# Ordering of the token-tile loads against logits in the dispatch stage's sync-engine pipeline

A Trainium2 kernel in raw Bass, reviewed for correctness before it was run.

## The reference

~~~python
import numpy as np
import jax
import jax.numpy as jnp
def _softmax(x, axis=-1):
    return jax.nn.softmax(x, axis=axis)
def _gelu(x):
    return jax.nn.gelu(x, approximate=True)
def _silu(x):
    return jax.nn.silu(x)
def _sigmoid(x):
    return jax.nn.sigmoid(x)
def _layernorm(x, axis=-1, eps=1e-05):
    m = jnp.mean(x, axis=axis, keepdims=True)
    v = jnp.var(x, axis=axis, keepdims=True)
    return (x - m) / jnp.sqrt(v + eps)
def _scatter_add(tgt, idx, src, axis=0):
    return tgt.at[idx].add(src)
def _segment_sum(src, seg, n):
    return jax.ops.segment_sum(src, seg, n)
kernel_name = 'mk_seq_preln_d1_jaxref_r8_9fd931'
def setup_inputs(seed: int=0):
    np.random.seed(seed)
    _w = jnp.asarray
    def _L0_attn_setup():
        import jax, jax.numpy as jnp
        import numpy as np
        N_EMBD = 128
        N_HEAD = 16
        HEAD_DIM = N_EMBD // N_HEAD
        KV_RANK = 32
        Q_RANK = 64
        ROPE_DIM = 32
        B, T = (2, 256)
        EPS = 1e-06
        def _rope_tables(T, dim):
            inv_freq = 1.0 / 10000.0 ** (np.arange(0, dim, 2, dtype=np.float32) / dim)
            t = np.arange(T, dtype=np.float32)
            freqs = np.outer(t, inv_freq)
            emb = np.concatenate([freqs, freqs], -1)
            return (jnp.asarray(np.cos(emb)), jnp.asarray(np.sin(emb)))
        def _apply_rope(x, cos, sin):
            d2 = x.shape[-1] // 2
            x1, x2 = (x[..., :d2], x[..., d2:])
            rot = jnp.concatenate([-x2, x1], axis=-1)
            return x * cos[None, None, :, :] + rot * sin[None, None, :, :]
        key = jax.random.key(seed)
        ks = jax.random.split(key, 10)
        def w(k, fan_in, fan_out):
            return jax.random.normal(k, (fan_in, fan_out), dtype=jnp.float32) * fan_in ** (-0.5)
        return {'x': jax.random.normal(ks[0], (B, T, N_EMBD), dtype=jnp.float32), 'W_kv': w(ks[1], N_EMBD, KV_RANK), 'g_kv': jnp.ones((KV_RANK,), dtype=jnp.float32), 'W_kdec': w(ks[2], KV_RANK, N_HEAD * HEAD_DIM), 'W_vdec': w(ks[3], KV_RANK, N_HEAD * HEAD_DIM), 'W_q': w(ks[4], N_EMBD, Q_RANK), 'W_qdec': w(ks[5], Q_RANK, N_HEAD * HEAD_DIM), 'W_krope': w(ks[6], N_EMBD, N_HEAD * ROPE_DIM), 'W_qrope': w(ks[7], Q_RANK, N_HEAD * ROPE_DIM), 'W_o': w(ks[8], N_HEAD * HEAD_DIM, N_EMBD)}
    _L0_attn_in = _L0_attn_setup()
    def _L0_ffn_setup():
        import jax, jax.numpy as jnp
        import numpy as np
        T, Z, D_DIM = (8, 256, 128)
        N_EXP, P_SLOT, H = (64, 32, 128)
        LN_EPS = 1e-05
        key = jax.random.key(seed)
        k = jax.random.split(key, 5)
        s = 0.02
        return {'x': jax.random.normal(k[0], (T, Z, D_DIM), dtype=jnp.float32), 'phi_w': jax.random.normal(k[1], (N_EXP * P_SLOT, D_DIM), dtype=jnp.float32) * s, 'phi_b': jax.random.normal(k[2], (N_EXP * P_SLOT,), dtype=jnp.float32) * s, 'expert_w': jax.random.normal(k[3], (N_EXP, D_DIM, H), dtype=jnp.float32) * s, 'expert_b': jax.random.normal(k[4], (N_EXP, H), dtype=jnp.float32) * s}
    _L0_ffn_in = _L0_ffn_setup()
    _d = {'L0_attn_x': _L0_attn_in['x'], 'L0_attn_W_kv': _L0_attn_in['W_kv'], 'L0_attn_g_kv': _L0_attn_in['g_kv'], 'L0_attn_W_kdec': _L0_attn_in['W_kdec'], 'L0_attn_W_vdec': _L0_attn_in['W_vdec'], 'L0_attn_W_q': _L0_attn_in['W_q'], 'L0_attn_W_qdec': _L0_attn_in['W_qdec'], 'L0_attn_W_krope': _L0_attn_in['W_krope'], 'L0_attn_W_qrope': _L0_attn_in['W_qrope'], 'L0_attn_W_o': _L0_attn_in['W_o'], 'L0_ffn_phi_w': _L0_ffn_in['phi_w'], 'L0_ffn_phi_b': _L0_ffn_in['phi_b'], 'L0_ffn_expert_w': _L0_ffn_in['expert_w'], 'L0_ffn_expert_b': _L0_ffn_in['expert_b']}
    _x0 = _d['L0_attn_x']
    _d['L0_attn_x'] = jax.random.normal(jax.random.fold_in(jax.random.key(seed), 1), (16, 256, 128), dtype=_x0.dtype)
    del _x0
    return _d
def reference(L0_attn_x, L0_attn_W_kv, L0_attn_g_kv, L0_attn_W_kdec, L0_attn_W_vdec, L0_attn_W_q, L0_attn_W_qdec, L0_attn_W_krope, L0_attn_W_qrope, L0_attn_W_o, L0_ffn_phi_w, L0_ffn_phi_b, L0_ffn_expert_w, L0_ffn_expert_b):
    def _L0_attn_ref(x, W_kv, g_kv, W_kdec, W_vdec, W_q, W_qdec, W_krope, W_qrope, W_o):
        import jax, jax.numpy as jnp
        import numpy as np
        N_EMBD = 128
        N_HEAD = 16
        HEAD_DIM = N_EMBD // N_HEAD
        KV_RANK = 32
        Q_RANK = 64
        ROPE_DIM = 32
        B, T = (2, 256)
        EPS = 1e-06
        def _rope_tables(T, dim):
            inv_freq = 1.0 / 10000.0 ** (np.arange(0, dim, 2, dtype=np.float32) / dim)
            t = np.arange(T, dtype=np.float32)
            freqs = np.outer(t, inv_freq)
            emb = np.concatenate([freqs, freqs], -1)
            return (jnp.asarray(np.cos(emb)), jnp.asarray(np.sin(emb)))
        def _apply_rope(x, cos, sin):
            d2 = x.shape[-1] // 2
            x1, x2 = (x[..., :d2], x[..., d2:])
            rot = jnp.concatenate([-x2, x1], axis=-1)
            return x * cos[None, None, :, :] + rot * sin[None, None, :, :]
        Bx, Tx, C = x.shape
        kv_c = x @ W_kv
        kv_c = kv_c * jax.lax.rsqrt(jnp.mean(kv_c * kv_c, axis=-1, keepdims=True) + EPS) * g_kv
        q_c = x @ W_q
        def heads(y, d):
            return y.reshape(Bx, Tx, N_HEAD, d).transpose(0, 2, 1, 3)
        k_content = heads(kv_c @ W_kdec, HEAD_DIM)
        v = heads(kv_c @ W_vdec, HEAD_DIM)
        q_content = heads(q_c @ W_qdec, HEAD_DIM)
        k_rope = heads(x @ W_krope, ROPE_DIM)
        q_rope = heads(q_c @ W_qrope, ROPE_DIM)
        cos, sin = _rope_tables(Tx, ROPE_DIM)
        q_rope = _apply_rope(q_rope, cos, sin)
        k_rope = _apply_rope(k_rope, cos, sin)
        q = jnp.concatenate([q_content, q_rope], axis=-1)
        k = jnp.concatenate([k_content, k_rope], axis=-1)
        scale = 1.0 / jnp.sqrt(jnp.float32(q.shape[-1]))
        scores = jnp.einsum('bhqd,bhkd->bhqk', q, k) * scale
        causal = jnp.tril(jnp.ones((Tx, Tx), dtype=bool))
        scores = jnp.where(causal[None, None], scores, jnp.float32(-jnp.inf))
        attn = jax.nn.softmax(scores, axis=-1)
        out = jnp.einsum('bhqk,bhkd->bhqd', attn, v)
        out = out.transpose(0, 2, 1, 3).reshape(Bx, Tx, N_HEAD * HEAD_DIM)
        return out @ W_o
    def _L0_ffn_ref(x, phi_w, phi_b, expert_w, expert_b):
        import jax, jax.numpy as jnp
        import numpy as np
        T, Z, D_DIM = (8, 256, 128)
        N_EXP, P_SLOT, H = (64, 32, 128)
        LN_EPS = 1e-05
        t, z, d = x.shape
        n = expert_w.shape[0]
        p = phi_w.shape[0] // n
        logits = (jnp.einsum('tzd,ed->tze', x, phi_w) + phi_b).reshape(t, z, n, p)
        D = jax.nn.softmax(logits, axis=3)
        C = jax.nn.softmax(logits, axis=2)
        X_tilde = jnp.einsum('tznp,tzd->npd', D, x)
        X_tilde = jnp.clip(X_tilde, -33000.0, 65000.0)
        mu = jnp.mean(X_tilde, axis=-1, keepdims=True)
        var = jnp.mean(jnp.square(X_tilde - mu), axis=-1, keepdims=True)
        X_tilde = (X_tilde - mu) * jax.lax.rsqrt(var + LN_EPS)
        X_tilde = jnp.tanh(X_tilde)
        Y_tilde = jnp.einsum('npd,ndH->npH', X_tilde, expert_w) + expert_b[:, None, :]
        Y = jnp.einsum('tznp,npH->tzH', C, Y_tilde)
        return Y
    x = L0_attn_x
    x = x + _L0_attn_ref(_layernorm(x, axis=-1), L0_attn_W_kv, L0_attn_g_kv, L0_attn_W_kdec, L0_attn_W_vdec, L0_attn_W_q, L0_attn_W_qdec, L0_attn_W_krope, L0_attn_W_qrope, L0_attn_W_o)
    x = x + _L0_ffn_ref(_layernorm(x, axis=-1), L0_ffn_phi_w, L0_ffn_phi_b, L0_ffn_expert_w, L0_ffn_expert_b)
    return x
_drawn_inputs = setup_inputs
def setup_inputs(seed=0):
    import zlib
    import numpy as np
    out = dict(_drawn_inputs(seed))
    spreads = {'L0_attn_g_kv': (1.0, 0.2)}
    factors = {'L0_ffn_phi_b': 38.371}
    for name, (base, spread) in spreads.items():
        noise = np.random.default_rng([zlib.crc32(name.encode()), seed]).standard_normal(out[name].shape)
        drawn = base * np.exp(spread * noise) if base else spread * noise
        out[name] = jnp.asarray(drawn.astype(out[name].dtype))
    for name, factor in factors.items():
        out[name] = (out[name] * factor).astype(out[name].dtype)
    return out
~~~

## The kernel before

This version failed with a data race:

~~~text
RaceCondition: Single-core race (core 0)
WRITE(xth0) without proper synchronization with prior op READ(xth0) which is PE instruction #4279, but this WRITE is only synchronized with PE instructions through #4272. The current op is SDMA packets on HWDGE queue of SP (qSPDynamicHW) engines 0,1,2,3,4,5,6,7,8,9,10,11,12,13,14,15 (#647 on engine 0).
Prior Instruction I-5278 :  PE Matmult out=[dt.float32@lg_set+512:[[2048, 128], [1, 512]]] in=[dt.float32r@phT_l_set+512:[[2048, 128], [1, 512]], dt.float32r@xth0_set:[[128, 128], [1, 128]]] start_tensor_calc=False stop_tensor_calc=False tile_size=(128, 128) tile_position=(0, 0) 
Current Instruction I-4156 :  SP DMACopy out=[dt.float32@xth0_set:[[128, 128], [1, 128]]] in=[dt.float32@xT2h_set:R[SP_tmp_4154][[4096, 128], [1, 128]]] queue=qSPDynamicHW mode=Copy oob_is_err=True cce_op=AluOpType.bypass single_packet=False ant_dge_precooked=False  update:S[d_in0]+=16
~~~

Parts that the change does not touch are left out, as marked.

~~~python
import concourse.bass as bass
from concourse import mybir
from contextlib import ExitStack
F32 = mybir.dt.float32
F32R = mybir.dt.float32r
BF16 = mybir.dt.bfloat16
F16 = mybir.dt.float16
ALU = mybir.AluOpType
ACT = mybir.ActivationFunctionType
AX = mybir.AxisListType
BATCH, T, D = 16, 256, 128
HEADS, HD, ROPE = 16, 8, 32
QR, KVR = 64, 32
SCALE = float(HD + ROPE) ** -0.5
GROUPS, PER = 4, 4
EXPERTS, SLOTS = 64, 32
NS = EXPERTS * SLOTS
HALF, HALF_E = NS // 2, EXPERTS // 2
TILES = BATCH * T // 128
LN_EPS, RMS_EPS = 1e-5, 1e-6
CLIP_LOW, CLIP_HIGH = -33000.0, 65000.0
UNITS = 9
STACKED = 16 * 30
PLACES = [{(0, 1): 0, (0, 0): 1, (1, 1): 2}, {(0, 0): 0, (1, 1): 1, (0, 1): 2}]
CHUNK = 512
STEPS = BATCH * T // CHUNK
NCH = NS // 128
# ... lines 28 to 58 left out
def layer_kernel(nc, x, w_qkv, w_k, w_q, w_kcv, w_qc, g_kv, w_o, phi_t, phi_b, exp_w, exp_b,
                 c_ident, c_rope, c_mask, c_ones, c_same, c_dshift, c_cshift, c_expert,
                 content_d, max_d, out):
    with ExitStack() as stack:
        def sb(name, shape, dt=F32):
            return stack.enter_context(nc.sbuf_tensor(name, shape, dt))
# ... lines 65 to 78 left out
def attention(nc, x, w_qkv, w_k, w_q, w_kcv, w_qc, g_kv, w_o, c_ident, c_rope, c_mask,
              c_ones, content_d, max_d, x2, xn2, xT2h, xT2l, ident):
    with ExitStack() as stack:
        def sb(name, shape, dt=F32):
            return stack.enter_context(nc.sbuf_tensor(name, shape, dt))
        def pb(name, shape, dt=F32):
            return stack.enter_context(nc.psum_tensor(name, shape, dt))
        def sem(name):
            return stack.enter_context(nc.semaphore(name))
# ... lines 88 to 162 left out
        LOADS = 19
# ... lines 164 to 549 left out
                                    h = PER * j + g
                                    w = ones[:, g, :] if den else \
                                        vp[:, 1 - par, i, 32 * h:32 * h + 32]
                                    at = 128 * PLACES[j % 2][i, q]
                                    to = T * den + 128 * q
                                    ins = pe.matmul(
                                        acc[32 * j:32 * j + 32, to:to + 128], w,
                                        pt[:, g % 2, j, at:at + 128],
                                        start=(g == 0 and i == q == den == 0),
                                        stop=(g == 3 and i == q), skip_group_check=True)
                        ins.then_inc(pv_done, 1)
                    if cur:
                        wait(pe, xTl_ready, k + 1)
                        wait(pe, lT_ready, k + 1)
                        project(0)
                        project(1)
                    if prev:
                        wait(pe, mp_ready, k)
                        wait(pe, xT2_read, k - 1)
                        for i in range(2):
                            ins = pe.transpose(misc[0:32, 64 * i:64 * i + 64].bitcast(F16),
                                               mp[:, i].rearrange("p a h -> p (a h)"),
                                               ident16[:, :])
                        ins.then_inc(mT_ps, 1)
                    if cur:
                        for n in range(2, UNITS):
                            project(n)
                    if prev:
                        wait(pe, m_in, 16 * k)
                        for u in range(4):
                            keys_by_queries(u)
                        wait(pe, v_ready, k)
                        wait(pe, out_ready, k - 1)
                        weigh(0)
                        for g in range(1, 3):
                            keys_by_queries(2 * g + 2)
                            keys_by_queries(2 * g + 3)
                            weigh(g)
                        weigh(3)
                    if cur:
                        wait(pe, stack_in[par], STACKED * (pair + 1))
                        queries_by_keys(0)
                    if prev:
                        wait(pe, out_ready, k)
                        wait(pe, mT_ready, k)
                        for i in range(2):
                            ins = pe.matmul(misc[:, 128 * i:128 * i + 128],
                                            outT[:, 128 * i:128 * i + 128], wo[:, :],
                                            start=True, stop=True)
                        ins.then_inc(y_ps, 1)
                    if cur:
                        queries_by_keys(1)
                        wait(pe, x2_ready, k)
                        for i in range(2):
                            ins = pe.matmul(misc[:, 128 * i:128 * i + 128], lT[:, 2 + i, :],
                                            wkcv[:, 1, :], start=True, stop=True)
                        ins.then_inc(v_ps, 1)
                    if nxt:
                        wait(pe, xn_ready, k + 2)
                        wait(pe, v_ready, k + 1)
                        for i in range(2):
                            ins = pe.transpose(misc[:, 128 * i:128 * i + 128], xn[:, i, :],
                                               ident[:, :])
                        ins.then_inc(xT_ps, 1)
                    if cur:
                        queries_by_keys(2)
                    if nxt:
                        wait(pe, xT_ready, k + 2)
                        wait(pe, lat_read, k + 1)
                        for i in range(2):
                            ins = pe.matmul(misc[:, 96 * i:96 * i + 96],
                                            xT[:, 128 * i:128 * i + 128], wqkv[:, :],
                                            start=True, stop=True)
                        ins.then_inc(lat_ps, 1)
                    if cur:
                        for u in range(3, 6):
                            queries_by_keys(u)
                    if nxt:
                        wait(pe, lst_ready, k + 2)
                        for a in range(2):
                            for i in range(2):
                                ins = pe.transpose(
                                    misc[:, 256 * a + 128 * i:256 * a + 128 * i + 128],
                                    lst[:, i, 128 * a:128 * a + 128].bitcast(F32), ident[:, :])
                        ins.then_inc(lT_ps, 1)
                    if cur:
                        for u in range(6, 8):
                            queries_by_keys(u)
                    if prev:
                        wait(pe, xn2_ready, k)
                        if nxt:
                            wait(pe, lT_ready, k + 2)
                        elif cur:
                            wait(pe, v_ready, k + 1)
                        for i in range(2):
                            ins = pe.transpose(misc[:, 128 * i:128 * i + 128], xn2s[:, i, :],
                                               ident[:, :])
                        ins.then_inc(xT2_ps, 1)
                steps(pe, step)
                pe.wait_ge(xT2_done, BATCH)
def dispatch(nc, phi_t, phi_b, exp_w, exp_b, c_dshift, c_expert, xn2, xT2h, xT2l, ident, phT_h,
             phT_l, mcT, yt):
    with ExitStack() as stack:
        def sb(name, shape, dt=F32):
            return stack.enter_context(nc.sbuf_tensor(name, shape, dt))
        def pb(name, shape, dt=F32):
            return stack.enter_context(nc.psum_tensor(name, shape, dt))
        def sem(name):
            return stack.enter_context(nc.semaphore(name))
        ew = sb("ew", [128, EXPERTS, D])
        eb = sb("eb", [EXPERTS, D])
        e_rows = sb("e_rows", [EXPERTS, NCH, 128])
        xth = [sb(f"xth{i}", [128, 128], F32R) for i in range(4)]
        xtl = [sb(f"xtl{i}", [128, 128], F32R) for i in range(4)]
        xd = [sb(f"xd{i}", [128, D]) for i in range(4)]
        raw = sb("raw", [128, HALF])
        bias = sb("bias", [128, NS], BF16)
        braw, brest = sb("braw", [128, NCH]), sb("brest", [128, NCH])
        bpart = sb("bpart", [128, 3, NCH], BF16)
        ones_b = sb("ones_b", [128, 128], BF16)
        shift = sb("shift", [3 * HALF_E, HALF], F32R)
        identb = sb("identb_d", [128, 128], BF16)
        md = sb("md", [128, HALF_E])
        mdp = sb("mdp", [128, 3, HALF_E], F32R)
        mdT = sb("mdT", [3 * HALF_E, 2, 128], F32R)
        mc = sb("mc", [128, TILES, SLOTS])
        mc2, mcm, resc = sb("mc2", [128, SLOTS]), sb("mcm", [128, 2, SLOTS]), sb("resc", [128, SLOTS])
        mcp = sb("mcp", [128, 3, SLOTS], BF16)
        e = sb("e", [128, 4, HALF])
        den, rden = sb("den_d", [128, HALF_E]), sb("rden_d", [128, 2, HALF_E])
        xs = sb("xs", [128, NS])
        th = sb("th", [128, 2, 4, D])
        thT = sb("thT", [128, 2, 4, 128])
        st, mo = sb("st_d", [128, 4, 6]), sb("mo_d", [128, 4, 2])
        sv, power = sb("sv_d", [128, 2, 4]), sb("power_d", [128, 4])
        sr, nb = sb("sr_d", [128, 2, 4]), sb("nb_d", [128, 2, 4])
        lg = pb("lg", [128, 2, HALF])
        xacc = pb("xacc", [128, HALF])
        tp = pb("tp", [128, 2, 512])
        loaded, ew_in, filled, cast, setup_done = (sem("d_loaded"), sem("ew_in"), sem("d_filled"),
                                                   sem("d_cast"), sem("d_setup"))
        d_in = [sem(f"d_in{i}") for i in range(4)]
        xd_in = [sem(f"xd_in{i}") for i in range(4)]
        b_in, bpart_ready, bias_in = sem("b_in"), sem("bpart_ready"), sem("bias_in")
        lg_done, md_ready, mc_read, md_ps, mdT_ready = (sem("lg_done"), sem("md_ready"),
                                                        sem("mc_read"), sem("md_ps"),
                                                        sem("mdT_ready"))
        mcm_ready, passed = sem("mcm_ready"), sem("d_passed")
        mcp_ready, mc_ps, mcT_ready = sem("mcp_ready"), sem("mc_ps"), sem("mcT_ready")
        shifted, exp_done, den_ready, scaled, summed = (sem("shifted"), sem("d_exp"),
                                                        sem("den_ready"), sem("scaled"),
                                                        sem("summed"))
        xs_ready = sem("xs_ready")
        c_set, c_md, c_mc, c_den, c_ex = (sem("d_chain_setup"), sem("d_chain_md"),
                                          sem("d_chain_mc"), sem("d_chain_den"),
                                          sem("d_chain_ex"))
        sv_ready, sr_ready = sem("sv_ready"), sem("sr_ready")
        x_ps, sx_ready, th_ready, th_ps, thT_ready, y_ps, y_ready = (
            sem("x_ps"), sem("sx_ready"), sem("th_ready"), sem("th_ps"), sem("thT_ready"),
            sem("d_y_ps"), sem("d_y_ready"))
        def steps(eng, step):
            def rounds(u):
                return [None if not 0 <= u - lag < 2 * TILES else int(u - lag >= TILES)
                        for lag in (0, 1, 3)]
            for rnd in range(2):
                for r in range(4):
                    step(rnd, 0, r, *rounds(TILES * rnd + r))
                with eng.Fori(1, TILES // 4) as quad:
                    for r in range(4):
                        step(rnd, quad, r, rnd, rnd, rnd)
            for r in range(3):
                step(2, 0, r, *rounds(2 * TILES + r))
        with nc.Block() as block:
            @block.sync
            def _(sp):
                sp.dma_start(braw[:, :], phi_b.rearrange("(s c) -> s c", c=NCH)).then_inc(b_in, 16)
                sp.dma_start(xs[:, :], phi_t).then_inc(loaded, 16)
                sp.dma_start(raw[0:96, :], c_dshift).then_inc(loaded, 16)
                sp.dma_start(eb[:, :], exp_b).then_inc(ew_in, 16)
                sp.dma_start(e_rows[:, :, :], c_expert).then_inc(ew_in, 16)
                sp.wait_ge(filled, 1)
                for i in range(3):
                    sp.wait_ge(bpart_ready, i + 1)
                    sp.dma_start(bias[32 * i:32 * i + 1, :].rearrange("a (s c) -> a s c", c=NCH),
                                 bpart[:, i, :]).then_inc(bias_in, 16)
                def step(rnd, quad, r, make, shifts, use):
                    t = 4 * quad + r
                    u = TILES * rnd + t
                    wait(sp, summed, u - 4)
                    if make is not None:
                        at = bass.ds(128 * t, 128)
                        for dst, src in ((xth[r][:, :], xT2h[:, at]), (xtl[r][:, :], xT2l[:, at])):
                            sp.dma_start(dst.bitcast(F32), src.bitcast(F32)).then_inc(d_in[r], 16)
                    if shifts is not None:
                        at = bass.ds(t - 1 + TILES * (rnd - shifts), 1)
                        sp.dma_start(xd[(r - 1) % 4][:, :], xn2[:, at, :]
                                     .rearrange("p a d -> p (a d)")).then_inc(xd_in[(r - 1) % 4], 16)
                    if isinstance(quad, int) and rnd == 0 and r == 3:
                        sp.dma_start(ew[:, :, :], exp_w.rearrange("n d h -> d n h")
                                     ).then_inc(ew_in, 16)
                steps(sp, step)
            @block.gpsimd
            def _(pool):
                for n, (place, value) in enumerate(((bias[:, :], 0.0), (ones_b[:, :], 1.0),
                                                    (mdp[:, 2, :].bitcast(F32), 0.0),
                                                    (power[:, :], -0.5))):
                    pool.memset(place, value).then_inc(filled, 1)
                    pool.wait_ge(filled, n + 1)
                cmc = Chain(pool, c_mc)
                def step(rnd, quad, r, make, shifts, use):
                    t = 4 * quad + r
                    u = TILES * rnd + t
                    if shifts is not None:
                        wait(pool, den_ready, u)
                        w = e[:, (r - 1) % 4, :].rearrange("p (n s) -> p n s", s=SLOTS)
                        pool.tensor_tensor(w, w, rden[:, (r - 1) % 2, :].unsqueeze(2)
                                           .broadcast_to([128, HALF_E, SLOTS]),
                                           ALU.mult).then_inc(scaled, 1)
                    if make == 1:
                        cmc.start(t)
                        wait(pool, mcm_ready, t + 1)
                        wait(pool, mc_ps, t)
                        wait(pool, mcp_ready, t)
                        link = cmc.link
                        settle(pool, passed)
                        link(pool.tensor_copy(mcp[:, 0, :], mcm[:, r % 2, :]))
                        link(pool.tensor_tensor(resc[:, :], mcm[:, r % 2, :], mcp[:, 0, :],
                                                ALU.subtract))
                        settle(pool, passed)
                        link(pool.tensor_copy(mcp[:, 1, :], resc[:, :]))
                        pool.tensor_tensor(mcp[:, 2, :], resc[:, :], mcp[:, 1, :],
                                           ALU.subtract).then_inc(mcp_ready, 1)
                steps(pool, step)
                for g in range(4):
                    pool.wait_ge(sv_ready, g + 1)
                    pool.tensor_tensor(sr[:, g % 2, :], sv[:, g % 2, :], power[:, :],
                                       ALU.pow).then_inc(sr_ready, 1)
            @block.scalar
            def _(act):
                act.wait_ge(loaded, 32)
                act.activation(phT_h[:, :], xs[:, :], ACT.Copy).then_inc(cast, 1)
                act.activation(shift[:, :], raw[0:96, :], ACT.Copy).then_inc(cast, 1)
                act.activation(identb[:, :], ident[:, :], ACT.Copy).then_inc(cast, 1)
                def step(rnd, quad, r, make, shifts, use):
                    t = 4 * quad + r
                    u = TILES * rnd + t
                    if shifts is not None:
                        b = (r - 1) % 2
                        wait(act, md_ps, u)
                        wait(act, shifted, u - 2)
                        act.activation(mdT[:, b, :], tp[0:96, 0, 0:128],
                                       ACT.Copy).then_inc(mdT_ready, 1)
                        wait(act, shifted, u)
                        wait(act, summed, u - 4)
                        act.activation(e[:, (r - 1) % 4, :], lg[:, b, :],
                                       ACT.Exp).then_inc(exp_done, 1)
                        if shifts == 1:
                            tile = t - 1 + TILES * (rnd - shifts)
                            wait(act, mc_ps, tile + 1)
                            act.activation(mcT[:, bass.ds(128 * tile, 128)],
                                           tp[0:96, 1, 0:64].bitcast(BF16),
                                           ACT.Copy).then_inc(mcT_ready, 1)
                steps(act, step)
                for g in range(4):
                    act.wait_ge(sx_ready, g + 1)
                    wait(act, th_ps, g - 1)
                    for i in range(4):
                        ins = act.activation(th[:, g % 2, i, :],
                                             lg[:, 0, 512 * (g % 2) + 128 * i:
                                                512 * (g % 2) + 128 * i + 128], ACT.Tanh,
                                             bias=nb[:, g % 2, i:i + 1],
                                             scale=sr[:, g % 2, i:i + 1])
                    ins.then_inc(th_ready, 1)
                    act.wait_ge(th_ps, g + 1)
                    wait(act, y_ps, g - 1)
                    act.activation(thT[:, g % 2].rearrange("p i t -> p (i t)"),
                                   lg[:, 1, 512 * (g % 2):512 * (g % 2) + 512],
                                   ACT.Copy).then_inc(thT_ready, 1)
            @block.vector
            def _(dve):
                setup, cmd = Chain(dve, c_set), Chain(dve, c_md)
                cden, cex = Chain(dve, c_den), Chain(dve, c_ex)
                dve.wait_ge(b_in, 16)
                rest = braw
                for i in range(3):
                    dve.tensor_copy(bpart[:, i, :], rest[:, :]).then_inc(bpart_ready, 1)
                    if i < 2:
                        dve.wait_ge(bpart_ready, i + 1)
                        setup.link(dve.tensor_tensor(brest[:, :], rest[:, :], bpart[:, i, :],
                                                     ALU.subtract))
                        rest = brest
                dve.wait_ge(cast, 1)
                dve.tensor_tensor(phT_l[:, :], xs[:, :], phT_h[:, :].bitcast(F32),
                                  ALU.subtract).then_inc(setup_done, 1)
                def step(rnd, quad, r, make, shifts, use):
                    t = 4 * quad + r
                    u = TILES * rnd + t
                    if make is not None:
                        b = r % 2
                        by_slot = lg[:, b, :].rearrange("p (n s) -> p n s", s=SLOTS)
                        by_expert = lg[:, b, :].rearrange("p (n s) -> p s n", s=SLOTS)
                        cmd.start(u)
                        wait(dve, lg_done, u + 1)
                        wait(dve, md_ps, u)
                        wait(dve, md_ready, u)
                        cmd.link(dve.tensor_reduce(md[:, :], by_slot, AX.X, ALU.max))
                        cmd.link(dve.tensor_copy(mdp[:, 0, :], md[:, :]))
                        dve.tensor_tensor(mdp[:, 1, :], md[:, :], mdp[:, 0, :].bitcast(F32),
                                          ALU.subtract).then_inc(md_ready, 1)
                        mc_t = mc[:, bass.ds(t, 1), :].rearrange("p a s -> p (a s)")
                        if make == 1:
                            wait(dve, mcm_ready, t)
                        dve.tensor_reduce(mc_t if make == 0 else mc2[:, :], by_expert, AX.X,
                                          ALU.max).then_inc(mc_read, 1)
                    if shifts is not None:
                        cden.start(u - 1)
                        wait(dve, exp_done, u)
                        wait(dve, scaled, u - 2)
                        wait(dve, den_ready, u - 1)
                        cden.link(dve.tensor_reduce(
                            den[:, :], e[:, (r - 1) % 4, :].rearrange("p (n s) -> p n s", s=SLOTS),
                            AX.X, ALU.add))
                        dve.reciprocal(rden[:, (r - 1) % 2, :], den[:, :]).then_inc(den_ready, 1)
                    if make == 1:
                        wait(dve, mc_read, u + 1)
                        wait(dve, mcp_ready, t - 1)
                        dve.tensor_tensor(mcm[:, b, :], mc2[:, :], mc_t,
                                          ALU.max).then_inc(mcm_ready, 1)
                    if isinstance(quad, int) and use is not None and r == 2 and rnd > 0:
                        dve.wait_ge(summed, TILES * (use + 1))
                        dve.tensor_scalar(xs[:, HALF * use:HALF * use + HALF], xacc[:, :],
                                          CLIP_LOW, CLIP_HIGH, ALU.max,
                                          ALU.min).then_inc(xs_ready, 1)
                steps(dve, step)
                for g in range(4):
                    dve.wait_ge(x_ps, g + 1)
                    wait(dve, th_ready, g - 1)
                    src = lg[:, 0, 512 * (g % 2):512 * (g % 2) + 512]
                    for i in range(4):
                        ins = dve.bn_stats(st[:, i, :], src[:, 128 * i:128 * i + 128])
                    cex.link(ins)
                    for i in range(4):
                        ins = dve.bn_aggr(mo[:, i, :], st[:, i, :])
                    cex.link(ins)
                    dve.tensor_scalar(sv[:, g % 2, :], mo[:, :, 1], LN_EPS, None,
                                      ALU.add).then_inc(sv_ready, 1)
                    dve.wait_ge(sr_ready, g + 1)
                    dve.scalar_tensor_tensor(nb[:, g % 2, :], mo[:, :, 0], -1.0, sr[:, g % 2, :],
                                             ALU.mult, ALU.mult).then_inc(sx_ready, 1)
                    if g >= 1:
                        dve.wait_ge(y_ps, g)
                        dve.tensor_copy(yt[:, 4 * g - 4:4 * g, :].rearrange("p i h -> p (i h)"),
                                        xacc[:, 512 * ((g - 1) % 2):512 * ((g - 1) % 2) + 512]
                                        ).then_inc(y_ready, 1)
                dve.wait_ge(y_ps, 4)
                dve.tensor_copy(yt[:, 12:16, :].rearrange("p i h -> p (i h)"),
                                xacc[:, 512:1024]).then_inc(y_ready, 1)
            @block.tensor
            def _(pe):
                pe.wait_ge(cast, 3)
                pe.wait_ge(filled, 3)
                pe.wait_ge(setup_done, 1)
                pe.wait_ge(bias_in, 48)
                def step(rnd, quad, r, make, shifts, use):
                    t = 4 * quad + r
                    u = TILES * rnd + t
                    if shifts is not None:
                        wait(pe, md_ready, u)
                        wait(pe, mdT_ready, u - 1)
                        pe.transpose(tp[0:96, 0, 0:128],
                                     mdp[:, :, :].bitcast(F32).rearrange("p a n -> p (a n)"),
                                     ident[:, :]).then_inc(md_ps, 1)
                    if make is not None:
                        b = r % 2
                        turn = TILES // 4 * rnd + quad
                        wait(pe, d_in[r], 32 * (turn + 1))
                        wait(pe, exp_done, u - 1)
                        for j in range(2):
                            w = slice(HALF * make + 512 * j, HALF * make + 512 * j + 512)
                            bank = lg[:, b, 512 * j:512 * j + 512]
                            pe.matmul(bank, ones_b[:, :], bias[:, w], start=True, stop=False)
                            pe.matmul(bank, xth[r][:, :], phT_h[:, w], start=False, stop=False)
                            pe.matmul(bank, xth[r][:, :], phT_l[:, w], start=False, stop=False)
                            ins = pe.matmul(bank, xtl[r][:, :], phT_h[:, w], start=False,
                                            stop=True)
                        ins.then_inc(lg_done, 1)
                    if shifts is not None:
                        b = (r - 1) % 2
                        wait(pe, mdT_ready, u)
                        wait(pe, mc_read, u)
                        for j in range(2):
                            ins = pe.matmul(lg[:, b, 512 * j:512 * j + 512], mdT[:, b, :],
                                            shift[:, 512 * j:512 * j + 512], start=False,
                                            stop=True, skip_group_check=True)
                        ins.then_inc(shifted, 1)
                    if use is not None:
                        b = (r - 3) % 4
                        first = isinstance(quad, int) and r == 3
                        last = isinstance(quad, int) and r == 2
                        turn = TILES // 4 * rnd + quad
                        wait(pe, scaled, u - 2)
# ... lines 951 to 1003 left out
def combine(nc, phi_b, c_cshift, c_same, x2, xT2h, xT2l, ident, phT_h, phT_l, mcT, yt, out):
    with ExitStack() as stack:
        def sb(name, shape, dt=F32):
            return stack.enter_context(nc.sbuf_tensor(name, shape, dt))
        def pb(name, shape, dt=F32):
            return stack.enter_context(nc.psum_tensor(name, shape, dt))
        def sem(name):
            return stack.enter_context(nc.semaphore(name))
# ... lines 1012 to 1024 left out
        loaded, cast = sem("c_loaded"), sem("c_cast")
        lg_done, exp_done, sum_ready, den_ps = (sem("c_lg"), sem("c_exp"), sem("c_sum"),
                                                sem("c_den"))
        scaled, y_ps, yT_ready, t_ps, res_ready = (sem("c_scaled"), sem("c_y"), sem("c_yT"),
# ... lines 1029 to 1040 left out
        with nc.Block() as block:
# ... lines 1042 to 1057 left out
            def _(act):
                act.wait_ge(loaded, 48)
                act.activation(shift[:, :], rawc[:, :], ACT.Copy).then_inc(cast, 1)
                def step(pair, par, make, use, end):
# ... lines 1062 to 1066 left out
                    if make:
                        wait(act, y_ps, q - 1)
                        for c in range(NCH):
                            wait(act, lg_done, NCH * q + c + 1)
                            act.activation(e[par][:, c, :], lg[:, c % 4, :], ACT.Exp,
                                           bias=sbias[:, c:c + 1]).then_inc(exp_done, 1)
# ... lines 1073 to 1119 left out
            def _(pe):
                pe.wait_ge(cast, 1)
                pe.wait_ge(loaded, 48)
                def step(pair, par, make, use, end):
                    q = 2 * pair + par
                    at = bass.ds(CHUNK * q, CHUNK)
                    def logits(c):
# ... lines 1127 to 1132 left out
                        pe.matmul(bank, phT_l[:, w], xT2h[:, at], start=False,
                                  stop=True).then_inc(lg_done, 1)
                    if make:
                        logits(0)
# ... lines 1137 to 1167 left out
def kernel(**inputs):
# ... lines 1169 to 1181 left out
    rope = np.tile(rope, (GROUPS, 1, 1)).astype(np.float32)
# ... lines 1183 to 1211 left out
    args = [nc.dram_tensor(f"in_{n}", v.shape, F32, kind="ExternalInput").ap()
            for n, v in arrays.items()]
    content_d = nc.dram_tensor("content_d", (2, 128, 2 * T), F16, kind="Internal").ap()
    max_d = nc.dram_tensor("max_d", (2 * HEADS, T), F16, kind="Internal").ap()
    out = nc.dram_tensor("out", (BATCH, T, D), F32, kind="ExternalOutput").ap()
# ... lines 1217 to 1220 left out
~~~

## The change

The dispatch stage streams 32 token tiles twice through four-slot rings `xth`, `xtl` and `xd`, which the sync engine fills and the tensor engine consumes. Slot reuse is paced by `summed`, which counts tiles whose accumulation into `xacc` has finished. The change adds a wait on `lg_done` at the end of the sync engine's prologue. The first reuse of a logits operand slot then follows the first tile's logit matmuls, and the steady-state loop gains no extra wait.

~~~diff
--- before.py
+++ after.py
@@ -746,8 +746,9 @@
                                      .rearrange("p a d -> p (a d)")).then_inc(xd_in[(r - 1) % 4], 16)
                     if isinstance(quad, int) and rnd == 0 and r == 3:
                         sp.dma_start(ew[:, :, :], exp_w.rearrange("n d h -> d n h")
                                      ).then_inc(ew_in, 16)
+                        sp.wait_ge(lg_done, 1)
                 steps(sp, step)
             @block.gpsimd
             def _(pool):
                 for n, (place, value) in enumerate(((bias[:, :], 0.0), (ones_b[:, :], 1.0),
~~~

## The check

The check is the build for the chip, then a run in the instruction-level simulator with its race detector on. The run must end, and the outputs must be finite and agree with the reference within bounds. The ways it can end:

A. it passes
B. a data race: two accesses to the same memory (SBUF, PSUM or DRAM) that nothing orders, a PSUM bank conflict among them
C. a semaphore race: a wait that different increments can meet, or an increment or clear that is not ordered with a wait and can change what the wait sees
D. deadlock or hang: instructions wait on each other for ever, whether the build finds the cycle, the simulator stops, or the run times out
E. NaN or inf turns up in an output or on the way
F. wrong values: finite, but they differ from the reference by more than the check allows
G. a read of memory that was never written or still holds another tile's data, or an access out of bounds
H. the build refuses the kernel: no space, an operand or instruction that the hardware rules do not allow, or a check of the builder such as low-precision accumulation
I. the chip stops the program with an error

## The review, before the run

**The reported race.** PE step u makes logits for tile u, shifts tile u-1 and accumulates tile u-3. `summed` therefore reaches u-4 at PE step u-2. SP step u runs `wait(sp, summed, u - 4)` and then overwrites `xth[r]` and `xtl[r]`, last read by PE step u-4.

- For u >= 5 the wait needs a real increment from PE step u-2. That follows the step u-4 matmuls in PE order.
- For u = 4 the value is 0, so nothing is awaited. This is the only hole on these slots.
- The message agrees. The read uses `phT_l_set+512` and `xth0`, so it is make = 0, j = 1. It is seven instructions past #4272, which makes it the seventh of the eight matmuls of step 0.

**What the new wait covers.** `sp.wait_ge(lg_done, 1)` sits under `isinstance(quad, int) and rnd == 0 and r == 3`. It is emitted once, after SP step 3 and before the loop's first trip, quad = 1. The first `lg_done` increment is on the last j = 1 matmul of step 0, which reads `xtl[0]` and follows all four `xth[0]` reads. Both slot-0 writes are ordered. Slots 1 to 3 at u = 5, 6, 7 need `summed` >= 1, 2, 3, which come from PE steps 3, 4, 5.

**Write after write and `d_in`.** Each tile adds 2 × 16 to `d_in[r]`, and PE waits for `32 * (turn + 1)`. The turn-1 DMAs for slot 0 now start after PE has passed its wait for 32. Increments of two turns cannot mix there, and later slots follow through `summed`.

**Deadlock.** `lg_done` = 1 needs `cast` 3, `filled` 3, `setup_done`, `bias_in` 48 and `d_in[0]` 32. SP issues every DMA behind these before the new wait. `exp_done` is awaited at -1 in step 0, and `shifts` is None. Nothing in PE step 0 needs SP step 4. In steady state SP step u needs PE step u-2, which uses loads from SP step u-2 or earlier.

**Semaphore use.** In the visible code only PE increments `lg_done`, and it only rises. Adding SP as a waiter beside DVE is harmless.

**Other rings:**
- `xd[(r - 1) % 4]`: the old tile u-5 is counted by `summed` = u-4. Exact, and slot 3 at u = 4 is a first use.
- `e`: ACT waits for `summed` u-4 before writing tile u-1 over tile u-5. Safe.
- `lg[:, b]`: PE waits for `exp_done` u-1, covering tile u-2. The shift waits for `mc_read`, so DVE's reads precede it, and ACT's Exp waits for `shifted`. No bank overlap found.
- `tp` bank 0: the transpose waits for `mdT_ready` u-1. Safe.
- `mdT`: ACT waits for `shifted` u-2. Safe.
- `rden`: DVE waits for `scaled` u-2. Safe.
- `mdp` and `md`: DVE waits for `md_ps` u and `md_ready` u. Safe.
- `mcm`, `mc2`, `mcp`: guarded by `mcp_ready` t-1, `mcm_ready` t and `mc_ps` t. Safe.
- Expert phase: `nb` and `sr` are freed by `th_ready` g-1, and `sv` by `sr_ready`. Safe.

**Round boundary.** At u = 32 the wait is for 28, a real count. At u = 64 only the `xd` load for tile 63 remains, behind `summed` >= 60.

**Build, shapes, numerics.** One ordinary semaphore wait is added. No tile, dtype, address or arithmetic changes, so space, uninitialised reads and values are untouched.

**Least trusted place.** The earlier run stopped at the start of dispatch. The `xacc` hand-over on `xs_ready`, the `xd_in` waits, the mc transposes into `tp` bank 1 and most of combine are not shown here. Attention ended before the reported race, so it is less of a worry. A second race hidden behind the first is the main residual risk, but every visible ring has a matching distance.

Chances: A 83%, B 7%, C 2%, D 2%, E 1%, F 3%, G 1%, H 0.5%, I 0.5%.

Forecast: A

## The result

The version passed the check.

## Why

**The two runs.** The versions differ by one line, `sp.wait_ge(lg_done, 1)`. Without it the detector stopped at a write to `xth0` against a PE read of `xth0`. With it the whole check passed. The missing order was therefore one that this wait supplies.

**Why the old code had a hole at one step only.** SP step u runs `wait(sp, summed, u - 4)` and then refills slot r, last read by PE step u-4. The `rounds` lags put the use of tile u-3 in PE step u, so `summed` can reach u-4 only at PE step u-2. This assumes one increment per used tile, on a line not printed.
- At u = 5, 6, 7 the wait asks for 1, 2, 3, which come from PE steps 3, 4, 5. Those are later in PE order than steps 1, 2, 3, the readers of the slots.
- At u = 4 the wait asks for 0, and a semaphore that starts at 0 already meets it. SP could overwrite `xth[0]` and `xtl[0]` before PE step 0 had read them.

The tool text fits. The logits of a step take four matmuls for j = 0 and four for j = 1, and the second `xth` matmul of j = 1 is the seventh. The report names `phT_l_set+512`, which is `make` = 0 and j = 1. The read is #4279 and SP was ordered through #4272, seven earlier, which matches step 0 if waits carry no number.

**Why the new wait closes it.** Its guard `isinstance(quad, int) and rnd == 0 and r == 3` is true once, after SP step 3 and before the first loop trip. The increment `ins.then_inc(lg_done, 1)` stands after the j loop, on the last `xtl` matmul. All four `xth[0]` reads and both `xtl[0]` reads of step 0 come no later in PE order. The wait is needed once only, since later steps have a real `summed` value.

**Why it does not hang.** In SP code order, the loads of steps 0 to 3, `bias`, `phi_t` and the setup constants come before the wait. PE step 0 needs `d_in[0]` = 32, setup semaphores that depend on those DMAs, and `filled`, which comes from GpSimd memsets that wait for nothing else, and its `exp_done` wait is for -1.

**A second effect.** Two DMAs per turn share `d_in[r]`, and PE waits for `32 * (turn + 1)`. Without the new wait, turn-1 loads of slot 0 could add to the count before both turn-0 loads had landed. Now they are issued only after PE has passed 32.

**Small slips, all not run:**
- Increment on the last j = 0 matmul: the j = 1 read in the report would again be unordered.
- `wait_ge(lg_done, 5)`: SP stands at this wait before its step 4 loads. PE step 4 waits for `d_in[0]` = 64 before the fifth increment. SP waits for PE and PE for SP, for ever.
- The wait before SP step 0: PE would wait for `d_in[0]` = 32 from loads behind that wait, which is also a deadlock.
- The wait only inside the loop after step 4's DMAs: too late for the first refill.

**Other rings.** `xd[(r - 1) % 4]` at SP step u replaces tile u-5, and `summed` = u-4 counts tiles 0 to u-5, so the distance is exact. The pass covers these rings as well as `lg`, `e`, `tp`, `mdT` and combine.

**Not settled.** The body of `wait` and the line that increments `summed` are not printed. No run shows what the wait costs in time, or whether another cure, such as a distance of u-3, would also pass.

## On a chip

The Trainium skill's page "PSUM — Partial Sum Buffer" says that an increment attached to the producing engine instruction fires on its completion, which is what `ins.then_inc(lg_done, 1)` needs on a chip. Nothing shown tells how the timing, the `F32R` split products or the ScalarE functions come out on a chip, since the pass is from the simulator.

## The review in hindsight

The forecast was right. The deciding step was "For u = 4 the value is 0, so nothing is awaited. This is the only hole on these slots." It was followed by tying the increment to the last j = 1 matmul and by counting the later waits as real ones. The review also matched the reported read to the seventh matmul of step 0 instead of accepting the wait as plausible.

The deadlock check was concrete: it listed what PE step 0 needs and placed each DMA before the new wait.

Two premises went unmarked. One is that `summed` rises once per used tile, which the description of the change states but no printed line shows. The other is that PE waits carry no instruction number, on which the count from #4272 to #4279 depends. The pass agrees with both without proving either.

## What to carry to other kernels

When a ring is paced by a wait of the form "u minus a constant", work out the first reuse of each slot: a value of 0 orders nothing, even where every later trip is exact. Where a one-time wait is meant to close such a hole, check that it stands before the first reuse, that it covers every slot whose first reuse has a value of 0, that its increment comes no earlier than the completion of the last read of the slot by any engine, and that everything this increment needs from the waiting engine is issued ahead of the wait. Where several DMAs share one semaphore, check too that the next turn's loads cannot fill the count of this turn.
